# A change to a kernel

A Trainium2 kernel in raw Bass. Each change is traced through the code before it is run; then its result is given, and at the end why.

## The inputs

From the reference program:

~~~python
kernel_name = 'mk_flamingo_gated_d1_seqx_r4_f0c29f'
~~~

The reference program's inputs, by name, type and shape:

~~~text
x: float32 [64, 128, 512]
ctx_2048: float32 [64, 128, 512]
g_xattn: float32 [1]
g_ffn: float32 [1]
L0_xattn_Wh: float32 [4, 128, 128]
L0_xattn_wg_w: float32 [512, 512]
L0_xattn_wo_w: float32 [512, 512]
L0_xattn_gn_gamma: float32 [512]
L0_xattn_gn_beta: float32 [512]
L0_ffn_gate_w: float32 [1408, 512]
L0_ffn_up_w: float32 [1408, 512]
L0_ffn_down_w: float32 [512, 1408]
L0_ffn_gate_s: float32 [1408]
L0_ffn_up_s: float32 [1408]
L0_ffn_down_s: float32 [512]
~~~

## The kernel

This version passes the check below. Parts that the changes do not touch are left out, as marked.

~~~python
import numpy as np
import concourse.bass as bass
from concourse import mybir
from contextlib import ExitStack
B, S, D, H, HD, NI = 64, 128, 512, 4, 128, 11
# ... lines 6 to 18 stand in the diff
    + ["ad", "ahi", "alo", "flag", "vlo", "vlop", "wolo", "y1", "y2", "wy", "wylo", "wyb", "x2b", "x1", "st2", "mv2", "xn2", "ds", "h", "hlo"]
    + ["oe", "of"])
# ... lines 21 to 23 left out
    def wait_ge(self, name, value):
        if self.seen.get(name, 0) < value:
            self.seen[name] = value
            self.engine.wait_ge(self.s[name], value)
# ... lines 28 to 36 stand in the diff
        p.wait_ge("h", 11 * g + j + 1)
    else:
        p.wait_ge("oe", 4 * g + j - 11 + 1)
def gated_layer(nc, x, ctx_t, wh, wh_t, wg, wo, gate_t, up_t, down_t, cols, rows, decay, eye, out):
    f32, f32r, u32, i32 = mybir.dt.float32, mybir.dt.float32r, mybir.dt.uint32, mybir.dt.int32
    ALU = mybir.AluOpType
    ACT = mybir.ActivationFunctionType
    AX = mybir.AxisListType
    stack = ExitStack()
    with stack:
        def sb(name, shape, dt=f32):
# ... lines 48 to 69 stand in the diff
            return v.rearrange(f"p ({' '.join(names)} n) -> p {' '.join(names)} n", **dims)
        xnt = [[part(16 * b + 8 * i, 512, k=4) for i in range(2)] for b in range(2)]
        whs = part(32, 128, q=2, h=4)
        zt = part(36, 512, q=2, h=4)
        ct = [[part(52 + 16 * b + 8 * i, 512, h=4) for i in range(2)] for b in range(2)]
        def wh_and_z(q, h, b):
            at = 8192 + 512 * q + 128 * h
            apart = 1024 + 1536 * q + 384 * h + 128 * b
            return reg[:, at:at + 2 * apart].rearrange("p (a n) -> p a n", a=2)[:, :, 0:128]
        hid = [part(22 * i, 512, i=NI) for i in range(2)]
        vs_later = [part(52 + 4 * i, 512, b=2) for i in range(2)]
# ... lines 81 to 93 stand in the diff
        tg = sb("tg", [128, 2])
        st = sb("st", [128, 4, 6])
        mv = sb("mv", [128, 8, 2])
        rs = sb("rs", [128, 8])
# ... lines 98 to 110 stand in the diff
        ptb = stack.enter_context(nc.psum_tensor("ptb", [128, 4, 128], f32))
        pyb = stack.enter_context(nc.psum_tensor("pyb", [128, 512], f32))
        pz = [po[:, i, :, :].rearrange("p a n -> p (a n)") for i in range(2)]
        v_s = nc.dram_tensor("v_scratch", [128, B, D], f32, kind="Internal").ap()
        w_s = nc.dram_tensor("w_scratch", [128, B, D], f32, kind="Internal").ap()
        gate_s = nc.dram_tensor("gate_scratch", [D, INTER], f32, kind="Internal").ap()
        up_s = nc.dram_tensor("up_scratch", [D, INTER], f32, kind="Internal").ap()
# ... lines 118 to 123 stand in the diff
        ct_v = ctx_t.rearrange("(h p) n -> p h n", p=128)
        down_flat = down_t.rearrange("(p a) n -> p (a n)", p=128)
        wo_v = wo.rearrange("(k p) n -> p k n", p=128)
# ... lines 127 to 132 stand in the diff
            return {1: of_ps(1, 0), 2: of_ps(1, 1), 3: pyb[:, :].rearrange("p (k n) -> p k n", k=4)}.get(t, ptb[:, :, :])
# ... lines 134 to 141 left out
        def py(t):
            if t in (1, 3):
                return banks[0]
            return ptb[:, :, :].rearrange("p k n -> p (k n)") if t % 2 else pyb[:, :]
# ... lines 146 to 158 left out
        def _(e):
# ... lines 160 to 174 left out
            def v_store(t):
                p.wait_ge("vev", t + 1)
                e.dma_start(v_s[:, t, :], tmp[:, 2 + t % 2, :]).then_inc(s[f"vst{t % 2}"], 16)
            def w_store(t):
                p.wait_ge("wev", t + 1)
# ... lines 180 to 186 stand in the diff
                if q >= 4:
                    p.wait_ge("vlop", q - 3)
                elif q:
                    p.wait_ge("vlo", q)
                else:
                    p.wait_ge("ctlo", ctl(NG - 1, 3))
                p.wait_ge("vst0", 16 * (q + 1))
                p.wait_ge("vst1", 16 * (q + 1))
                e.dma_start(raw[:, 0:2, :], v_s[:, 2 * q:2 * q + 2, :]).then_inc(s["vld"], 16)
# ... lines 196 to 215 left out
            def residual(q):
                p.wait_ge(f"x1s{q % 2}", 16 * (q // 2 + 1))
                if q >= 2:
                    p.wait_ge(f"out{q % 2}", 16 * (q // 2))
                else:
                    p.wait_ge("wolo", 4)
                    p.wait_ge("alo", 1)
                e.dma_start(xr[:, 4 + 2 * (q % 2):6 + 2 * (q % 2), :], x1_s[:, 2 * q:2 * q + 2, :]).then_inc(s[f"res{q % 2}"], 16)
            def out_store(q):
                p.wait_ge("of", 2 * q + 2)
                e.dma_start(out_v[:, 2 * q:2 * q + 2, :], xr[:, 4 + 2 * (q % 2):6 + 2 * (q % 2), :]).then_inc(s[f"out{q % 2}"], 16)
            def wy_out(t):
                p.wait_ge("wyb", t - 3)
                if t >= 6:
                    p.wait_ge("wyl", 64 * (t // 2 - 2))
                e.dma_start(wy_s[t % 2], tbuf[:, t % 2, :]).then_inc(s[f"wys{t % 2}"], 16)
# ... lines 232 to 237 stand in the diff
                    to = dst[32 * a:32 * a + 32, :, :].rearrange("r c (x j) -> r c x j", j=32)
                    e.dma_start(to, src[a]).then_inc(s[name], 16)
# ... lines 240 to 259 left out
            e.dma_start(tmp[:, :, :], wg.rearrange("(k p) n -> p k n", p=128)).then_inc(s["wgr"], 16)
            x_load(3)
            e.dma_start(colsb[:, :], cols).then_inc(s["cols"], 16)
# ... lines 263 to 278 stand in the diff
                    v_store(4 * g)
                    v_store(4 * g + 1)
                    p.wait_ge("xn", 63)
                    e.dma_start(xr[:, 4:7, :], wo_v[:, 0:3, :]).then_inc(s["wor"], 16)
# ... lines 283 to 306 left out
                w_store(4 * g + (2 if g < NG - 2 else 1))
                if 9 <= g < 13:
                    low_load(g - 1, 0)
# ... lines 310 to 316 stand in the diff
            v_load(2)
# ... lines 318 to 322 left out
            w_load(4)
# ... lines 324 to 336 stand in the diff
                    if step == 0 and g == 0:
                        x1_store(0)
                        x1_store(1)
# ... lines 340 to 345 stand in the diff
                            x1_store(q)
                        if piece == 3:
# ... lines 348 to 355 stand in the diff
                                w_load(2 * q + 3)
# ... lines 357 to 368 stand in the diff
            e.dma_start(out_v[:, B - 1, :], xr[:, 7, :]).then_inc(s["out1"], 16)
# ... lines 370 to 373 left out
        def _(e):
# ... lines 375 to 428 left out
            def x2_pair_hi(q):
                p.wait_ge("x2l", 64 * (q - 1))
                p.wait_ge("um", 11 * (q // 2))
                e.copy(x2_pair(q, 0), turned[1][:, :, :]).then_inc(s["tb2h"])
# ... lines 433 to 438 stand in the diff
                if m >= 3:
                    p.wait_ge("hlo", m - 2)
# ... lines 441 to 506 left out
# ... lines 507 to 527 stand in the diff
# ... lines 528 to 554 left out
            def v_acc(t):
                p.wait_ge("vev", t + 1)
                if t:
                    p.wait_ge("acc", t)
# ... lines 559 to 575 stand in the diff
            def wo_lo(k):
                p.wait_ge("wohi", k + 1)
                p.wait_ge("v", B)
                e.tensor_tensor(wos[1][k], wo_from(k), f(wos[0][k]), ALU.subtract).then_inc(s["wolo"])
# ... lines 580 to 619 left out
                e.scalar_tensor_tensor(xr[:, t % 4, :], py(t), tg[:, 0:1], xr[:, t % 4, :], ALU.mult, ALU.add).then_inc(s["x1"])
# ... lines 621 to 637 left out
                e.tensor_tensor(x2_to(t, 1), bank_y(t), f(x2_to(t, 0)), ALU.subtract).then_inc(s["tb2e"])
            def x2_blocks(t):
                p.wait_ge("xn2", t + 1)
                if t >= 6:
                    p.wait_ge("x2s", 16 * (t // 2 - 2))
                e.transpose(xbuf[:, t % 2, :], xn[:, t % 2, :]).then_inc(s["x2b"])
# ... lines 644 to 649 stand in the diff
                p.wait_ge("um", m + 1)
# ... lines 651 to 661 stand in the diff
                e.tensor_tensor(xr[:, 4 + t % 4, :], xr[:, 4 + t % 4, :], yb, ALU.add).then_inc(s["of"])
# ... lines 663 to 682 left out
            for g in range(NG):
# ... lines 684 to 717 left out
# ... lines 718 to 724 stand in the diff
# ... lines 725 to 727 left out
# ... lines 728 to 737 stand in the diff
            e.tensor_tensor(xr[:, 7, :].rearrange("p (h n) -> p h n", h=4), acc,
                            xr[:, 3, :].rearrange("p (h n) -> p h n", h=4), ALU.mult).then_inc(s["ad"])
            p.wait_ge("ad", 1)
            e.scalar_tensor_tensor(xr[:, 7, :], xr[:, 7, :], -1.0, xr[:, 7, :], ALU.mult, ALU.max).then_inc(s["ad"])
# ... lines 742 to 788 left out
            e.tensor_scalar(ds, ds, tg[:, 1:2], None, ALU.mult).then_inc(s["ds"])
            y_stats(4)
# ... lines 791 to 797 stand in the diff
                    if step == 0 and g:
# ... lines 799 to 804 stand in the diff
                            x2_blocks(t + 1)
                        if piece == 10:
# ... lines 807 to 817 left out
                    for q, piece in pieces(15 * g + step):
                        t = 2 * q
                        if piece == 9:
                            x1(t)
# ... lines 822 to 831 stand in the diff
            p = Program(e, s)
            powers = [0]
            def power(dst, var, eps, name):
                e.tensor_scalar(dst, var, eps, None, ALU.add).then_inc(s["eps"])
# ... lines 836 to 847 left out
            def ct_split(g, h):
# ... lines 849 to 852 left out
                e.tensor_copy(hi, raw[:, h, :]).then_inc(s["cthi"])
                p.wait_ge("cthi", ctl(g, h))
                e.tensor_tensor(lo, raw[:, h, :], f(hi), ALU.subtract).then_inc(s["ctlo"])
            def v_pair_lo(q):
                p.wait_ge("vhi", q + 1)
                e.tensor_tensor(vs_of(q)[1], raw[:, 0:2, :], f(vs_of(q)[0]), ALU.subtract).then_inc(s["vlop"])
# ... lines 859 to 869 stand in the diff
# ... lines 870 to 874 left out
            for g in range(NG - 1):
# ... lines 876 to 887 left out
# ... lines 888 to 893 stand in the diff
# ... lines 894 to 897 left out
# ... lines 898 to 917 stand in the diff
            def three(dst, lhs, rhs, k, n):
                for i, (a, b) in enumerate(((0, 0), (0, 1), (1, 0))):
                    last = e.matmul(dst, lhs[a], rhs[b], start=(k == 0 and i == 0), stop=(k == n - 1 and i == 2))
                return last
            def four(bank, src):
                for k in range(4):
                    last = e.transpose(bank[:, k, :], src[:, 128 * k:128 * k + 128], ident[:, :])
# ... lines 925 to 968 left out
            def o(q):
# ... lines 970 to 973 left out
                for h in range(4):
                    last = three(po[:, h // 2, :, 128 * (h % 2):128 * (h % 2) + 128], [a[:, h, :] for a in a_parts],
# ... lines 976 to 994 left out
            def wo_mm(t, ks):
                if 0 in ks:
                    p.wait_ge(*(("tbwe", t + 1) if t < 4 else ("wylo", t // 2 - 1)))
                    p.wait_ge("wolo", 4)
                    p.wait_ge(*{0: ("wev", LATE), 1: ("vev", B), 4: ("x1", 3), 5: ("tb2e", 4)}.get(t, ("x1", t - 1)))
                for k in ks:
# ... lines 1001 to 1020 stand in the diff
                if n >= 2:
                    slot_free(p, n - 2)
                for which, (wt, name) in enumerate(((gate, "gm"), (up, "um"))):
                    for k in range(4):
                        last = product(exact, banks[2 * (n % 2) + which], wt[:, k, 128 * j:128 * j + 128],
                                       [x2t[0][:, k, :], x2t[1][:, k, :]], k, 4, True)
                    last.then_inc(s[name])
            def down_mm(exact, g, t):
                n = 15 * g + 11 + t
                sl = slice(128 * t, 128 * t + 128)
                slot_free(p, n - 2)
                p.wait_ge("hlo", 11 * g + 10)
                if g == 0:
                    p.wait_ge("dld", 16)
# ... lines 1035 to 1044 stand in the diff
                                o(q)
                            if piece == 9:
# ... lines 1047 to 1055 left out
            for h in range(4):
                last = e.matmul(pz[0][:, 128 * h:128 * h + 128], wt[:, h, :], wt[:, h, :], start=True, stop=True)
# ... lines 1058 to 1150 left out
        gamma=L0_xattn_gn_gamma, beta=L0_xattn_gn_beta, gw=L0_ffn_gate_w, uw=L0_ffn_up_w, dw=L0_ffn_down_w,
# ... lines 1152 to 1175 left out
~~~

## The check

Each version is built for the chip and then run in the instruction-level simulator with its race detector on. The run must end, and the outputs must be finite and agree with the reference within bounds. A version can fail by a data race, a semaphore race, a deadlock, NaN or inf, wrong values, a read of memory that it has not written, or a refusal by the build. The simulator fills memory that was never written with NaN and refuses most reads of bytes that still belong to an earlier tile.

## Change 1, to the kernel above

~~~diff
--- before.py
+++ after.py
@@ -6,13 +6,18 @@
 INTER = NI * 128
 NG = B // 4
 LATE = B - 4
+NS = 8
+NP = (NG - NS) // 2
 SEMAPHORES = (
     ["xf", "eye", "whr", "whr2", "wgr", "cols", "rows", "dec", "wor", "wor3", "dld", "outb", "lowld", "vld"]
     + [f"xl{i}" for i in range(4)]
     + [f"{name}{i}" for name in ("ct", "vst", "wst", "wl", "xa", "x1s", "res", "out") for i in range(2)]
     + ["wys0", "wys1", "wyl", "x2s", "x2l"]
-    + [f"scr{c}" for c in range(12)] + [f"wld{c}" for c in range(8)]
-    + ["ones", "eps", "rs", "rs2", "cthi", "ctlo"]
+    + ["scr0", "scr1", "wld0", "wld1"]
+    + ["ones", "eps", "rs", "rs2", "cthi", "ctlo", "sadd", "p15"]
+    + ["wq0", "wq1", "wq2", "sst", "gst"]
+    + ["p1", "p2", "p3", "p4", "p5", "p6", "p7", "p1c", "p5c", "sa", "sb", "oph", "hsh"]
+    + ["sand", "opt", "opl", "hsl", "u2", "c12", "c21", "c22", "ha", "hb"]
     + ["G", "tbx", "tbw", "tb2", "z", "v", "w", "lows", "o", "wo", "gm", "um", "dn"]
     + ["tbxh", "tbwh", "tb2h", "Ghi", "whhi", "cthf", "zhi", "wghi", "vev", "wev", "vhi", "wohi", "tg", "si", "hhi"]
     + ["st", "mv", "xn", "tbxe", "tbwe", "tb2e", "Glo", "whlo", "ctlf", "zlo", "wglo", "acc", "and", "low", "lowm"]
@@ -28,9 +33,12 @@
 def ctl(g, h):
     return 4 * g + h - 1
 def first_step(q):
-    return 15 * (q - 3) // 4 + 1 if q > 2 else -2
+    return 7 * (q - 3) // 2 + 1 if q > 2 else -2
 def pieces(n):
     return [(q, n - first_step(q)) for q in range(2, B // 2) if 0 <= n - first_step(q) <= 12]
+def split_parts(t):
+    n, i = divmod(t - 4 * NS, 8)
+    return 9 * n + i + 2
 def slot_free(p, n):
     g, j = divmod(n, 15)
     if j < 11:
@@ -48,22 +56,29 @@
             return stack.enter_context(nc.sbuf_tensor(name, shape, dt))
         def f(ap):
             return ap.bitcast(f32)
-        gate = sb("gate", [128, 4, INTER], f32r)
-        up = sb("up", [128, 4, INTER], f32r)
+        at = {}
+        def placed(name, shape, dt=f32):
+            at[name] = -(-nc.sbuf_base // 32) * 32
+            return sb(name, shape, dt)
+        def over(name, base, kib, shape, dt=f32):
+            return nc.alloc_sbuf_tensor_at(name, shape, dt, offset=at[base] + int(1024 * kib))
+        gate = placed("gate", [128, 4, INTER], f32r)
+        up = placed("up", [128, 4, INTER], f32r)
         xreg = sb("xreg", [128, NI * 512], f32r)
         wgs = [xreg[:, 2048 * i:2048 * i + 2048].rearrange("p (k n) -> p k n", k=4) for i in range(2)]
         gs_ = [xreg[:, 4096 + 512 * i:4608 + 512 * i].rearrange("p (h n) -> p h n", h=4) for i in range(2)]
         g4 = [xreg[:, 4096 + 512 * i:4608 + 512 * i] for i in range(2)]
-        misc = sb("misc", [128, 1216])
+        misc = placed("misc", [128, 1216])
         acc = misc[:, 0:512].rearrange("p (h n) -> p h n", h=4)
         stg = misc[:, 512:1216]
         tbuf = misc[:, 0:1024].rearrange("p (t n) -> p t n", t=2)
-        turned = [sb(f"turned{i}", [128, 4, 256]) for i in range(2)]
-        xbuf = sb("xbuf", [128, 2, 512])
+        wyt = [placed(f"wyt{i}", [128, 4, 256], f32r) for i in range(2)]
+        turned = [placed(f"turned{i}", [128, 4, 256]) for i in range(2)]
         down = xreg[:, 0:NI * 512].rearrange("p (i n) -> p i n", i=NI)
-        a_sb = [sb(f"a{i}", [128, 512], f32r) for i in range(2)]
+        a_sb = [placed(f"a{i}", [128, 512], f32r) for i in range(2)]
+        xbuf = placed("xbuf", [128, 2, 512])
         a_parts = [a[:, :].rearrange("p (h n) -> p h n", h=4) for a in a_sb]
-        reg = sb("reg", [128, 84 * 256], f32r)
+        reg = placed("reg", [128, 84 * 256], f32r)
         def part(kib, n, **dims):
             v = reg[:, 256 * kib:256 * kib + n * int(np.prod(list(dims.values())))]
             names = list(dims)
@@ -81,13 +96,12 @@
         x2t = [part(68 + 8 * i, 512, k=4) for i in range(2)]
         wos = [[reg[:, 256 * kib:256 * kib + 512] for kib in (60, 62, 64, 66)],
                [reg[:, 256 * kib:256 * kib + 512] for kib in (44, 46, 48, 50)]]
-        wyt = [sb(f"wyt{i}", [128, 4, 256], f32r) for i in range(2)]
         vs_first = [part(4 + 4 * i, 512, b=2) for i in range(2)]
         wyt_first = [part(2 * i, 128, k=4) for i in range(2)]
-        xr = sb("xr", [128, 8, 512])
-        xn = sb("xn", [128, 2, 512])
+        xr = placed("xr", [128, 8, 512])
+        xn = placed("xn", [128, 2, 512])
         tmp = sb("tmp", [128, 4, 512])
-        raw = sb("raw", [128, 4, 512])
+        raw = placed("raw", [128, 4, 512])
         colsb = sb("colsb", [128, 2 * NI + 2])
         rowsb = sb("rowsb", [128, 3, 512])
         ident = sb("ident", [128, 128])
@@ -98,13 +112,26 @@
         st2 = sb("st2", [128, 4, 6])
         mv2 = sb("mv2", [128, 8, 2])
         rs2 = sb("rs2", [128, 8])
-        low = sb("low", [128, 24])
         lowm = sb("lowm", [128, 1])
         ones = sb("ones", [128, 1])
         nhalf = sb("nhalf", [128, 1])
         flag = sb("flag", [1, 1], i32)
         gamma, beta, ds = rowsb[:, 0, :], rowsb[:, 1, :], rowsb[:, 2, :]
         yb = tmp[:, 3, :]
+        sums = over("sums", "wyt0", 0, [128, 6, 4, 128])
+        lowacc = over("lowacc", "wyt0", 12, [128, 768], u32)
+        units = [("gate", 4 * i) for i in range(11)] + [("reg", 68 + 4 * i) for i in range(3)]
+        oper = [[over(f"op{i}{part}", *units[2 * i + part], [128, 2, 512], f32r) for part in range(2)] for i in range(7)]
+        fa = over("fa", "reg", 44, [128, 2, 4, 256])
+        fb = over("fb", "reg", 60, [128, 2, 4, 256])
+        hall = over("hall", "reg", 0, [128, NI, 1024])
+        hsp = [[over(f"hsp{b}{part}", "wyt0", 11 * b + 5.5 * part, [128, NI, 128], f32r) for part in range(2)] for b in range(2)]
+        wbuf = [over(f"wbuf{i}", *place, [128, 2, 7, 128], f32r) for i, place in enumerate((("reg", 52), ("raw", 0), ("xr", 0)))]
+        p1b = [over(f"p1b{i}", "xn", 2 * i, [128, 512]) for i in range(2)]
+        p5b = [over(f"p5b{i}", "misc", 2 * i, [128, 512]) for i in range(2)]
+        u2b = over("u2b", "reg", 80, [128, 512])
+        c12b = over("c12b", "reg", 82, [128, 512])
+        c22b, c21b = gamma, beta
         ps = [stack.enter_context(nc.psum_tensor(f"ps{i}", [128, 4, 2, 128], f32)) for i in range(2)]
         banks = [p[:, 2 * i:2 * i + 2, :, :].rearrange("p a b n -> p (a b n)") for p in ps for i in range(2)]
         po = stack.enter_context(nc.psum_tensor("po", [128, 2, 2, 256], f32))
@@ -118,6 +145,7 @@
         down_s = nc.dram_tensor("down_scratch", [INTER, D], f32, kind="Internal").ap()
         wy_s = nc.dram_tensor("wy_scratch", [2, 128, D], f32, kind="Internal").ap()
         x2_s = nc.dram_tensor("x2_scratch", [B // 2, 2, 128, D], f32, kind="Internal").ap()
+        ws_s = nc.dram_tensor("ws_scratch", [NI, 128, 2, 7, 128], f32, kind="Internal").ap()
         x1_s = nc.dram_tensor("x1_scratch", [128, B, D], f32, kind="Internal").ap()
         x_v = x.rearrange("b s d -> s b d")
         out_v = out.rearrange("b s d -> s b d")
@@ -127,6 +155,20 @@
         chunks = ([(gate_t[128 * k:128 * k + 128, :], gate_s[128 * k:128 * k + 128, :], gate[:, k, :]) for k in range(4)]
                   + [(up_t[128 * k:128 * k + 128, :], up_s[128 * k:128 * k + 128, :], up[:, k, :]) for k in range(4)]
                   + [(down_t[352 * k:352 * k + 352, :], down_s[352 * k:352 * k + 352, :], None) for k in range(4)])
+        G1, G2, U2, S1, S2, S3, S4 = range(7)
+        A1, B2, A2, T1, T3, T2, T4 = range(7)
+        bank_p1 = [banks[1], banks[3]]
+        bank_p5 = [banks[0], banks[2]]
+        bank_p6 = pz
+        def before_split(o):
+            a1, a2, b1, b2 = fa[:, :, 0:2, :], fa[:, :, 2:4, :], fb[:, :, 0:2, :], fb[:, :, 2:4, :]
+            return {A1: a1, T1: a1, A2: a2, T4: a2, T3: b1, B2: b2, T2: b2}[o]
+        def split(o, i):
+            return oper[o][i][:, :, :].rearrange("p k (h n) -> p h k n", h=2)
+        def down_bank(t):
+            if t < 4 * NS:
+                return banks[2 * ((15 * (t // 4) + 11 + t % 4) % 2)]
+            return py(t)
         def of_ps(i, half):
             return ps[i][:, 2 * half:2 * half + 2, :, :].rearrange("p a b n -> p (a b) n")
         def bank_x(t):
@@ -180,7 +222,7 @@
                 e.dma_start(w_s[:, t, :], tmp[:, t % 2, :]).then_inc(s[f"wst{t % 2}"], 16)
             def low_load(c, half):
                 n = 2 * c + half
-                p.wait_ge("low", n)
+                p.wait_ge("and", n)
                 at = 1408 * (c - 8) + 704 * half
                 e.dma_start(stg[:, :], down_flat[:, at:at + 704]).then_inc(s["lowld"], 16)
             def v_load(q):
@@ -232,6 +274,40 @@
             def x2_out(q):
                 p.wait_ge("x2b", 2 * q - 2)
                 e.dma_start(x2_s[q].rearrange("t p n -> p t n"), xbuf[:, :, :]).then_inc(s["x2s"], 16)
+            def sums_store(u):
+                k, half = divmod(u, 2)
+                j0, j1 = ((0, 6), (6, 11))[half]
+                p.wait_ge("sadd", 4 * u + 4)
+                e.dma_start(ws_s[j0:j1, :, k, S1:S4 + 1, :].rearrange("j p o n -> p j (o n)"),
+                            sums[:, 0:j1 - j0, :, :].rearrange("p j o n -> p j (o n)")).then_inc(s["sst"], 16)
+            def weights_copy(o):
+                src, row = {G1: (gate_s, 0), G2: (gate_s, 256), U2: (up_s, 256)}[o]
+                for k in range(2):
+                    e.dma_start(ws_s[:, :, k, o, :].rearrange("j p n -> p j n"),
+                                src[row + 128 * k:row + 128 * k + 128, :].rearrange("p (j n) -> p j n", n=128)).then_inc(s["gst"], 16)
+            def weights_in(n):
+                if n < 3:
+                    p.wait_ge("sst", 64)
+                    p.wait_ge("gst", 96)
+                if n == 0:
+                    p.wait_ge("o", B // 2)
+                if n == 1:
+                    p.wait_ge("wyb", B - 4)
+                    p.wait_ge("vlop", B // 2 - 3)
+                if n == 2:
+                    p.wait_ge("x1s0", 16 * (B // 4))
+                    p.wait_ge("x1s1", 16 * (B // 4))
+                if n >= 3:
+                    p.wait_ge("p4", n - 2)
+                e.dma_start(f(wbuf[n % 3][:, :, :, :]), ws_s[n % NI]).then_inc(s[f"wq{n % 3}"], 16)
+            def pair_in(q):
+                p.wait_ge("x2s", 16 * (q - 1))
+                if q < 2 * NS + 4:
+                    p.wait_ge("wo", B)
+                else:
+                    p.wait_ge("opl", 7 * ((q - 2 * NS) // 4))
+                to = fb if q % 4 < 2 else fa
+                blocks_in(x2_s[q], to[:, q % 2, :, :], "x2l")
             def blocks_in(scratch, dst, name):
                 src = scratch.rearrange("t (u r) (c a j) -> a r c (t u) j", u=4, c=4, a=4)
                 for a in range(4):
@@ -263,16 +339,21 @@
             e.dma_start(rowsb[:, :, :], rows).then_inc(s["rows"], 16)
             for g in range(NG):
                 more = g + 1 < NG
+                if 10 <= g < 14:
+                    sums_store(g - 10)
                 if g == 0:
                     ct_load(1, 0)
                     ct_load(1, 1)
                 if g < 12:
+                    if g >= 8:
+                        p.wait_ge(f"scr{g % 2}", 16 * (g // 2))
                     src, dst, _ = chunks[g]
-                    e.dma_start(dst, src).then_inc(s[f"scr{g}"], 16)
+                    e.dma_start(dst, src).then_inc(s[f"scr{g % 2}"], 16)
                 if 1 <= g <= 8:
-                    p.wait_ge(f"scr{g - 1}", 16)
+                    p.wait_ge(f"scr{(g - 1) % 2}", 16 * ((g - 1) // 2 + 1))
+                    p.wait_ge(f"wld{(g - 1) % 2}", 16 * ((g - 1) // 2))
                     _, src, dst = chunks[g - 1]
-                    e.dma_start(f(dst), src).then_inc(s[f"wld{g - 1}"], 16)
+                    e.dma_start(f(dst), src).then_inc(s[f"wld{(g - 1) % 2}"], 16)
                 w_store(0 if g == 0 else 4 * g - (1 if more else 2))
                 if not more:
                     v_load(0)
@@ -310,7 +391,7 @@
                 if g == NG - 2:
                     p.wait_ge("xn", 60)
                     e.dma_start(xr[:, 3, :], decay).then_inc(s["dec"], 16)
-                    p.wait_ge("low", 24)
+                    p.wait_ge("and", 24)
                     e.dma_start(stg[:, 0:512], wo_v[:, 3, :]).then_inc(s["wor3"], 16)
             w_store(LATE - 1)
             x_again(1)
@@ -324,13 +405,13 @@
             w_load(5)
             w_store(LATE + 3)
             v_load(3)
-            for c in range(8, 12):
-                p.wait_ge(f"scr{c}", 16)
+            p.wait_ge("scr0", 96)
+            p.wait_ge("scr1", 96)
             p.wait_ge("w", B)
             p.wait_ge("v", B)
             p.wait_ge("ad", 1)
             e.dma_start(f(down), down_s.rearrange("(i p) n -> p i n", p=128)).then_inc(s["dld"], 16)
-            for g in range(NG):
+            for g in range(NS):
                 for step in range(15):
                     if step == 0 and g:
                         out_store(2 * g - 1)
@@ -340,6 +421,8 @@
                     if step == 4:
                         residual(2 * g)
                         residual(2 * g + 1)
+                    if g == 0 and 5 <= step < 8:
+                        weights_copy((G1, G2, U2)[step - 5])
                     for q, piece in pieces(15 * g + step):
                         if piece == 12:
                             x2_out(q)
@@ -348,8 +431,8 @@
                             wy_out(2 * q)
                             if q + 1 < B // 2:
                                 w_load(2 * q + 2)
-                            if q + 2 < B // 2:
-                                v_load(q + 2)
+                        if piece == 2 and q + 2 < B // 2:
+                            v_load(q + 2)
                         if piece == 4:
                             wy_out(2 * q + 1)
                             if q + 1 < B // 2:
@@ -357,12 +440,39 @@
                             wy_in(q)
                         if piece == 6:
                             x_again(q)
-                    if g + 1 < NG and step == (9 if g else 11):
+                    if g + 1 < NS and step == (9 if g else 11):
                         x2_in(2 * g + 2)
-                    if g + 1 < NG and step == (12 if g else 14):
+                    if g + 1 < NS and step == (12 if g else 14):
                         x2_in(2 * g + 3)
+                    if g == NS - 1:
+                        if step == 5:
+                            for q in range(4):
+                                pair_in(2 * NS + q)
+                        if step in (8, 9, 10):
+                            weights_in(step - 8)
                     if step == 13:
                         out_store(2 * g)
+            out_store(2 * NS - 1)
+            for m in range(NP):
+                q = 2 * NS + 4 * m
+                for j in range(NI):
+                    n = NI * m + j
+                    if j == 3 and m + 1 < NP:
+                        for i in range(4):
+                            pair_in(q + 4 + i)
+                    if j == 2 and m:
+                        out_store(q - 1)
+                    if j == 6:
+                        residual(q)
+                        residual(q + 1)
+                    if n and n + 2 < NI * NP:
+                        weights_in(n + 2)
+                out_store(q)
+                residual(q + 2)
+                out_store(q + 1)
+                residual(q + 3)
+                if m + 1 < NP:
+                    out_store(q + 2)
             p.wait_ge("of", B - 1)
             e.dma_start(out_v[:, B - 2, :], xr[:, 6, :]).then_inc(s["outb"], 16)
             p.wait_ge("of", B)
@@ -433,6 +543,50 @@
             def hidden_hi(m):
                 p.wait_ge("h", m + 1)
                 e.copy(hid[0][:, m % 11, :], tmp[:, m % 3, :]).then_inc(s["hhi"])
+            def operand_hi(m, k):
+                o = (A1, B2, A2, T1, T3, T2, T4)[k]
+                if k == 0 and m == 0:
+                    p.wait_ge("um", NI * NS)
+                elif k == 0:
+                    p.wait_ge("p4", NI * m)
+                if k == 0:
+                    p.wait_ge("x2l", 64 * (2 * NS + 4 * m + 2))
+                if k >= 3:
+                    p.wait_ge("opt", 4 * m + {T1: 1, T3: 2, T2: 3, T4: 4}[o])
+                e.copy(split(o, 0), before_split(o)).then_inc(s["oph"])
+            def p1_copy(n):
+                p.wait_ge("p1", n + 1)
+                if n >= 2:
+                    p.wait_ge("c21", n - 1)
+                e.copy(p1b[n % 2][:, :], bank_p1[n % 2]).then_inc(s["p1c"])
+            def p5_copy(n):
+                p.wait_ge("p5", n + 1)
+                if n >= 2:
+                    p.wait_ge("c22", n - 1)
+                e.copy(p5b[n % 2][:, :], bank_p5[n % 2]).then_inc(s["p5c"])
+            def silu_a(n):
+                p.wait_ge("p2", n + 1)
+                if n >= 2:
+                    p.wait_ge("ha", n - 1)
+                else:
+                    p.wait_ge("hlo", NI * NS)
+                e.activation(tmp[:, n % 2, :], bank_p1[n % 2], ACT.Silu, scale=colsb[:, n % NI:n % NI + 1]).then_inc(s["sa"])
+            def silu_b(n):
+                p.wait_ge("c12", n + 1)
+                if n:
+                    p.wait_ge("hb", n)
+                e.activation(tmp[:, 2, :], c12b[:, :], ACT.Silu, scale=colsb[:, n % NI:n % NI + 1]).then_inc(s["sb"])
+            def split_hi(t, i0, i1):
+                m, i = divmod(t - 4 * NS, 8)
+                p.wait_ge("hb" if i < 4 else "ha", NI * m + i1)
+                if t >= 4 * NS + 2:
+                    p.wait_ge("dn", t - 1)
+                else:
+                    p.wait_ge("wo", B)
+                    p.wait_ge("wylo", B // 2 - 2)
+                    p.wait_ge("tb2e", 2 + 2 * NS)
+                    p.wait_ge("x2s", 16 * (B // 2 - 2))
+                e.copy(hsp[t % 2][0][:, i0:i1, :], hall[:, i0:i1, 128 * i:128 * i + 128]).then_inc(s["hsh"])
             def silu(g, j):
                 m, n = 11 * g + j, 15 * g + j
                 p.wait_ge("gm", m + 1)
@@ -507,21 +661,40 @@
             x2_hi(2)
             x2_hi(3)
             v_hi(3)
-            for g in range(NG):
+            for g in range(NS):
                 for step in range(15):
                     if 1 <= step <= 11:
                         hidden_hi(11 * g + step - 1)
+                    if g + 1 < NS and step == (11 if g else 12):
+                        x2_pair_hi(2 * g + 2)
+                    if g + 1 < NS and step == (13 if g else 14):
+                        x2_pair_hi(2 * g + 3)
                     if step < 11:
                         silu(g, step)
                     for q, piece in pieces(15 * g + step):
-                        if piece == 1 and q + 1 < B // 2:
+                        if piece == 0 and q + 1 < B // 2:
                             v_hi(q + 1)
                         if piece == 6:
                             wy_pair_hi(q)
-                    if g + 1 < NG and step == (11 if g else 12):
-                        x2_pair_hi(2 * g + 2)
-                    if g + 1 < NG and step == (13 if g else 14):
-                        x2_pair_hi(2 * g + 3)
+                    if g == NS - 1 and step >= 11:
+                        for k in ((0, 1, 2), (3, 4), (5,), (6,))[step - 11]:
+                            operand_hi(0, k)
+            for m in range(NP):
+                t = 4 * NS + 8 * m
+                for j in range(NI):
+                    n = NI * m + j
+                    p1_copy(n)
+                    p5_copy(n)
+                    if j == NI - 1:
+                        split_hi(t, 0, NI - 1)
+                    silu_a(n)
+                    silu_b(n)
+                split_hi(t, NI - 1, NI)
+                for i in range(7):
+                    split_hi(t + i + 1, 0, NI)
+                    if m + 1 < NP and i < 4:
+                        for k in ((0, 1, 2), (3, 4), (5,), (6,))[i]:
+                            operand_hi(m + 1, k)
         @block.vector
         def _(e):
             p = Program(e, s)
@@ -559,17 +732,26 @@
                     e.tensor_tensor(acc, acc, ps[t % 2][:, :, 1, :], ALU.add).then_inc(s["acc"])
                 else:
                     e.tensor_copy(acc, ps[0][:, :, 1, :]).then_inc(s["acc"])
-            def low_bits(c, half):
-                n = 2 * c + half
+            checks = {"and": 0, "sand": 0}
+            def low_bits(src, name):
+                p.wait_ge("ones", 3)
+                for other, count in checks.items():
+                    p.wait_ge(other, count)
+                width = src.shape[-1]
+                e.scalar_tensor_tensor(lowacc[:, 0:width], src.bitcast(u32), 0xFFF, lowacc[:, 0:width],
+                                       ALU.bitwise_and, ALU.bitwise_or).then_inc(s[name])
+                checks[name] += 1
+            def low_weights(c, half):
                 if c < 8:
-                    src = chunks[c][2][:, 704 * half:704 * half + 704].bitcast(u32)
-                    p.wait_ge(f"wld{c}", 16)
-                else:
-                    src = stg[:, :].bitcast(u32)
-                    p.wait_ge("lowld", 16 * (n - 15))
-                e.scalar_tensor_tensor(stg[:, :].bitcast(u32), src, 0xFFF, src, ALU.bitwise_and, ALU.bitwise_or).then_inc(s["and"])
-                p.wait_ge("and", n + 1)
-                e.tensor_reduce(low[:, n:n + 1], stg[:, :].bitcast(i32), AX.X, ALU.max).then_inc(s["low"])
+                    p.wait_ge(f"wld{c % 2}", 16 * (c // 2 + 1))
+                    low_bits(chunks[c][2][:, 704 * half:704 * half + 704], "and")
+                else:
+                    p.wait_ge("lowld", 16 * (2 * c + half - 15))
+                    low_bits(stg[:, :], "and")
+            def low_sums(u, quarter):
+                p.wait_ge("sadd", 4 * u + 4)
+                n = (768, 640)[u % 2]
+                low_bits(sums[:, :, :, :].rearrange("p j o n -> p (j o n)")[:, n * quarter:n * quarter + n], "sand")
             def v_lo(q):
                 p.wait_ge("vhi", q + 1)
                 e.tensor_tensor(vs_of(q)[1], raw[:, 0:2, :], f(vs_of(q)[0]), ALU.subtract).then_inc(s["vlo"])
@@ -644,6 +826,73 @@
             def x2_pair_lo(q):
                 p.wait_ge("tb2h", q + 3)
                 e.tensor_tensor(x2_pair(q, 1), turned[1][:, :, :], f(x2_pair(q, 0)), ALU.subtract).then_inc(s["tb2e"])
+            def combine(m, k):
+                a1, a2, b1, b2 = fa[:, :, 0:2, :], fa[:, :, 2:4, :], fb[:, :, 0:2, :], fb[:, :, 2:4, :]
+                dst, x, y = ((a1, b1, a1), (b1, b2, b1), (b2, b2, a1), (a2, a2, b2))[k]
+                p.wait_ge("opl", 7 * m + (1, 1, 2, 3)[k])
+                p.wait_ge("opt", 4 * m + k)
+                p.wait_ge("x2l", 64 * (2 * NS + 4 * m + 2))
+                e.tensor_tensor(dst, x, y, ALU.subtract).then_inc(s["opt"])
+            def operand_lo(m, k):
+                o = (A1, B2, A2, T1, T3, T2, T4)[k]
+                p.wait_ge("oph", 7 * m + k + 1)
+                e.tensor_tensor(split(o, 1), before_split(o), f(split(o, 0)), ALU.subtract).then_inc(s["opl"])
+            def prepare(m, stage):
+                if stage == 0:
+                    operand_lo(m, 0)
+                    operand_lo(m, 1)
+                    operand_lo(m, 2)
+                if stage == 1:
+                    combine(m, 0)
+                    combine(m, 1)
+                if stage == 2:
+                    operand_lo(m, 3)
+                    operand_lo(m, 4)
+                    combine(m, 2)
+                if stage == 3:
+                    operand_lo(m, 5)
+                    combine(m, 3)
+                    operand_lo(m, 6)
+            def u2(n):
+                p.wait_ge("p6", n + 1)
+                p.wait_ge("p1c", n + 1)
+                if n:
+                    p.wait_ge("c12", n)
+                else:
+                    p.wait_ge("um", NI * NS)
+                e.tensor_tensor(u2b[:, :], bank_p6[n % 2], p1b[n % 2][:, :], ALU.add).then_inc(s["u2"])
+            def c12(n):
+                p.wait_ge("p3", n + 1)
+                p.wait_ge("u2", n + 1)
+                if n:
+                    p.wait_ge("sb", n)
+                e.tensor_tensor(c12b[:, :], bank_p5[n % 2], u2b[:, :], ALU.add).then_inc(s["c12"])
+            def c22(n):
+                p.wait_ge("p7", n + 1)
+                p.wait_ge("p15", n + 1)
+                if n:
+                    p.wait_ge("hb", n)
+                e.tensor_tensor(c22b, bank_p6[n % 2], p5b[n % 2][:, :], ALU.add).then_inc(s["c22"])
+            def c21(n):
+                p.wait_ge("p4", n + 1)
+                if n:
+                    p.wait_ge("ha", n)
+                e.tensor_tensor(c21b, bank_p6[n % 2], p1b[n % 2][:, :], ALU.add).then_inc(s["c21"])
+            def hidden_of(n, src, gates, half, name):
+                j = n % NI
+                e.scalar_tensor_tensor(hall[:, j, 512 * half:512 * half + 512], src, colsb[:, NI + j:NI + j + 1], gates,
+                                       ALU.mult, ALU.mult).then_inc(s[name])
+            def hidden_b(n):
+                p.wait_ge("c22", n + 1)
+                p.wait_ge("sb", n + 1)
+                if n % NI == 0:
+                    p.wait_ge("dn", 4 * NS + 8 * (n // NI))
+                    p.wait_ge("hsl", 9 * (n // NI))
+                hidden_of(n, c22b, tmp[:, 2, :], 0, "hb")
+            def hidden_a(n):
+                p.wait_ge("c21", n + 1)
+                p.wait_ge("sa", n + 1)
+                hidden_of(n, c21b, tmp[:, n % 2, :], 1, "ha")
             def hidden(g, j):
                 m, n = 11 * g + j, 15 * g + j
                 p.wait_ge("si", m + 1)
@@ -651,11 +900,10 @@
                 e.scalar_tensor_tensor(tmp[:, m % 3, :], banks[2 * (n % 2) + 1], colsb[:, NI + j:NI + j + 1], tmp[:, m % 3, :],
                                        ALU.mult, ALU.mult).then_inc(s["h"])
             def finish(t):
-                g, j = divmod(t, 4)
                 p.wait_ge("dn", t + 1)
                 p.wait_ge("ds", 1)
                 p.wait_ge(*yb_read[0])
-                e.tensor_tensor(yb, banks[2 * ((15 * g + 11 + j) % 2)], ds, ALU.mult).then_inc(s["oe"])
+                e.tensor_tensor(yb, down_bank(t), ds, ALU.mult).then_inc(s["oe"])
                 yb_read[0] = ("of", t + 1)
                 p.wait_ge("oe", t + 1)
                 p.wait_ge(f"res{t // 2 % 2}", 16 * (t // 4 + 1))
@@ -718,7 +966,10 @@
                 xt_lo(n + 2)
                 norm(n + 3)
                 if 2 <= g < 14:
-                    low_bits(g - 2, 0)
+                    low_weights(g - 2, 0)
+                if 10 <= g < 14:
+                    low_sums(g - 10, 0)
+                    low_sums(g - 10, 1)
                 if n + 4 < B:
                     stats(n + 4)
                 v_acc(4 * g + 3)
@@ -728,10 +979,14 @@
                 if n + 5 < B:
                     stats(n + 5)
                 if 2 <= g < 14:
-                    low_bits(g - 2, 1)
+                    low_weights(g - 2, 1)
+                if 10 <= g < 14:
+                    low_sums(g - 10, 2)
+                    low_sums(g - 10, 3)
                 if g == NG - 2:
-                    p.wait_ge("low", 24)
-                    e.tensor_reduce(lowm[:, :], low[:, :], AX.X, ALU.max).then_inc(s["lowm"])
+                    p.wait_ge("and", 24)
+                    p.wait_ge("sand", 16)
+                    e.tensor_reduce(lowm[:, :], lowacc[:, :].bitcast(i32), AX.X, ALU.max).then_inc(s["lowm"])
             p.wait_ge("acc", B)
             p.wait_ge("dec", 16)
             p.wait_ge("xn", B)
@@ -791,7 +1046,7 @@
             y_scaled(4)
             y_stats(5)
             y_scaled(5)
-            for g in range(NG):
+            for g in range(NS):
                 for step in range(15):
                     if 1 <= step <= 11:
                         hidden(g, step - 1)
@@ -799,6 +1054,12 @@
                         finish(4 * g - 1)
                     if step >= 12:
                         finish(4 * g + step - 12)
+                    if g + 1 < NS and step == (11 if g else 12):
+                        x2_pair_lo(2 * g + 2)
+                    if g + 1 < NS and step == (13 if g else 14):
+                        x2_pair_lo(2 * g + 3)
+                    if g == NS - 1 and step >= 11:
+                        prepare(0, step - 11)
                     for q, piece in pieces(15 * g + step):
                         t = 2 * q
                         if piece == 11:
@@ -822,10 +1083,25 @@
                             stats2(t)
                             x1(t + 1)
                             stats2(t + 1)
-                    if g + 1 < NG and step == (11 if g else 12):
-                        x2_pair_lo(2 * g + 2)
-                    if g + 1 < NG and step == 14:
-                        x2_pair_lo(2 * g + 3)
+            for m in range(NP):
+                t = 4 * NS + 8 * m
+                finish(t - 1)
+                for j in range(NI):
+                    n = NI * m + j
+                    if j:
+                        c21(n - 1)
+                    u2(n)
+                    if j:
+                        hidden_a(n - 1)
+                    c12(n)
+                    c22(n)
+                    hidden_b(n)
+                c21(n)
+                hidden_a(n)
+                for i in range(7):
+                    if m + 1 < NP and i < 4:
+                        prepare(m + 1, i)
+                    finish(t + i)
             finish(B - 1)
         @block.gpsimd
         def _(e):
@@ -859,11 +1135,37 @@
             def wy_pair_lo(q):
                 p.wait_ge("tbwh", q + 3)
                 e.tensor_tensor(wyt[1][:, :, :], turned[0][:, :, :], f(wyt[0][:, :, :]), ALU.subtract).then_inc(s["wylo"])
+            def weight_sums(u):
+                k, half = divmod(u, 2)
+                cols = (slice(0, 768), slice(768, INTER))[half]
+                g1, g2, u1, u2 = [f(w[:, i, cols]).rearrange("p (j n) -> p j n", n=128)
+                                  for w, i in ((gate, k), (gate, 2 + k), (up, k), (up, 2 + k))]
+                to = [sums[:, 0:(6, 5)[half], o, :] for o in range(4)]
+                p.wait_ge("wld0", 64)
+                p.wait_ge("wld1", 64)
+                p.wait_ge("sst", 16 * u)
+                p.wait_ge("sand", 4 * u)
+                e.tensor_tensor(to[0], u1, u2, ALU.add).then_inc(s["sadd"])
+                p.wait_ge("sadd", 4 * u + 1)
+                e.tensor_tensor(to[1], to[0], g1, ALU.subtract).then_inc(s["sadd"])
+                e.tensor_tensor(to[2], g1, u1, ALU.subtract).then_inc(s["sadd"])
+                p.wait_ge("sadd", 4 * u + 2)
+                e.tensor_tensor(to[3], g2, to[1], ALU.subtract).then_inc(s["sadd"])
+            def p15(n):
+                p.wait_ge("p1c", n + 1)
+                p.wait_ge("p5c", n + 1)
+                e.tensor_tensor(p5b[n % 2][:, :], p5b[n % 2][:, :], p1b[n % 2][:, :], ALU.add).then_inc(s["p15"])
+            def split_lo(t, i0, i1):
+                p.wait_ge("hsh", split_parts(t) - (1 if i1 < NI else 0))
+                i = t % 8
+                e.tensor_tensor(hsp[t % 2][1][:, i0:i1, :], hall[:, i0:i1, 128 * i:128 * i + 128],
+                                f(hsp[t % 2][0][:, i0:i1, :]), ALU.subtract).then_inc(s["hsl"])
             def hidden_lo(m):
                 p.wait_ge("hhi", m + 1)
                 e.tensor_tensor(hid[1][:, m % 11, :], tmp[:, m % 3, :], f(hid[0][:, m % 11, :]), ALU.subtract).then_inc(s["hlo"])
             e.memset(ones[:, :], 1.0).then_inc(s["ones"])
             e.memset(nhalf[:, :], -0.5).then_inc(s["ones"])
+            e.memset(lowacc[:, :], 0).then_inc(s["ones"])
             p.wait_ge("ones", 2)
             rstd(0)
             rstd(1)
@@ -888,6 +1190,8 @@
                 if n + 5 < B:
                     rstd(n + 5)
                 ct_split(g + 1, 3)
+                if 9 <= g < 13:
+                    weight_sums(g - 9)
             y_rstd(0)
             y_rstd(1)
             y_rstd(2)
@@ -898,20 +1202,29 @@
             rstd2(3)
             y_rstd(4)
             y_rstd(5)
-            for g in range(NG):
+            v_pair_lo(3)
+            for g in range(NS):
                 for step in range(15):
                     if 1 <= step <= 11:
                         hidden_lo(11 * g + step - 1)
                     for q, piece in pieces(15 * g + step):
                         if piece in (0, 1):
                             y_rstd(2 * q + piece)
-                        if piece == 2 and q + 1 < B // 2:
+                        if piece == 1 and q + 1 < B // 2:
                             v_pair_lo(q + 1)
                         if piece == 7:
                             wy_pair_lo(q)
                         if piece == 9:
                             rstd2(2 * q)
                             rstd2(2 * q + 1)
+            for m in range(NP):
+                t = 4 * NS + 8 * m
+                for j in range(NI):
+                    p15(NI * m + j)
+                split_lo(t, 0, NI - 1)
+                split_lo(t, NI - 1, NI)
+                for i in range(1, 8):
+                    split_lo(t + i, 0, NI)
         @block.tensor
         def _(e):
             p = Program(e, s)
@@ -1001,20 +1314,20 @@
                     last = three(py(t), [q[:, k, :] for q in wyt_of(t)], [q[k] for q in wos], k, 4)
                 if 3 in ks:
                     last.then_inc(s["wo"])
-            def product(exact, dst, lhs, rhs, k, n, left):
+            def product(exact, dst, lhs, rhs, k, n, left, sums=False):
                 act, wt = (rhs, lhs) if left else (lhs, rhs)
                 pairs = [(wt, act[0]), (wt, act[1])] if exact else [(f(wt), f(act[0])), (wt, act[1])]
                 for i, (a, b) in enumerate(pairs):
                     l, r = (a, b) if left else (b, a)
-                    last = e.matmul(dst, l, r, start=(k == 0 and i == 0), stop=(k == n - 1 and i == 1))
+                    last = e.matmul(dst, l, r, start=(k == 0 and i == 0), stop=(k == n - 1 and i == 1), skip_group_check=sums)
                 return last
             def up_mm(exact, g, j):
                 n = 15 * g + j
                 if j == 0:
                     p.wait_ge("tb2e", 2 * g + 4)
                     if g == 0:
-                        for c in range(8):
-                            p.wait_ge(f"wld{c}", 16)
+                        p.wait_ge("wld0", 64)
+                        p.wait_ge("wld1", 64)
                         p.wait_ge("wev", B)
                         p.wait_ge("acc", B)
                         p.wait_ge("flag", 1)
@@ -1035,10 +1348,72 @@
                 for i in range(NI):
                     if i == NI - 1:
                         p.wait_ge("hlo", 11 * g + 11)
-                    last = product(exact, banks[2 * (n % 2)], [hid[0][:, i, sl], hid[1][:, i, sl]], down[:, i, :], i, NI, False)
+                    last = product(exact, down_bank(4 * g + t), [hid[0][:, i, sl], hid[1][:, i, sl]], down[:, i, :], i, NI, False)
+                last.then_inc(s["dn"])
+            def seven(exact, n):
+                m, j = divmod(n, NI)
+                w = wbuf[n % 3]
+                p1, p5, p6 = bank_p1[n % 2], bank_p5[n % 2], bank_p6[n % 2]
+                def add(dst, weight, o, k, total, w=w):
+                    for kt in range(2):
+                        last = product(exact, dst, w[:, kt, weight, :], [oper[o][i][:, kt, :] for i in range(2)], k + kt, total, True, True)
+                    return last
+                def p4(n):
+                    p.wait_ge("c22", n + 1)
+                    p.wait_ge("opl", 7 * (n // NI) + 7)
+                    add(bank_p6[n % 2], U2, T4, 4, 6, wbuf[n % 3]).then_inc(s["p4"])
+                p.wait_ge(f"wq{n % 3}", 16 * (n // 3 + 1))
+                if n >= 2:
+                    p.wait_ge("sa", n - 1)
+                else:
+                    p.wait_ge("h", NI * NS)
+                if j == 0:
+                    p.wait_ge("opl", 7 * m + 1)
+                add(p1, G1, A1, 0, 2).then_inc(s["p1"])
+                if n >= 2:
+                    p.wait_ge("c12", n - 1)
+                else:
+                    p.wait_ge("oe", 4 * NS - 1 + n)
+                if j == 0:
+                    p.wait_ge("opl", 7 * m + 4)
+                add(p5, S1, T1, 0, 2).then_inc(s["p5"])
+                if j:
+                    p4(n - 1)
+                if n >= 2:
+                    p.wait_ge("c21", n - 1)
+                else:
+                    p.wait_ge("y1", B)
+                if j == 0:
+                    p.wait_ge("opl", 7 * m + 6)
+                add(p6, S2, T2, 0, 2).then_inc(s["p6"])
+                p.wait_ge("p1c", n + 1)
+                add(p1, G2, A2, 2, 4).then_inc(s["p2"])
+                p.wait_ge("p5c", n + 1)
+                add(p5, S4, B2, 2, 4).then_inc(s["p3"])
+                p.wait_ge("u2", n + 1)
+                add(p6, S3, T3, 2, 4).then_inc(s["p7"])
+                if j == NI - 1:
+                    p4(n)
+            def down_of(exact, t):
+                if t < 4 * NS + 2:
+                    p.wait_ge("x1", B)
+                else:
+                    p.wait_ge("oe", t - 1)
+                p.wait_ge("hsl", split_parts(t) - (0 if t % 8 else 1))
+                for i in range(NI):
+                    if i == NI - 1:
+                        p.wait_ge("hsl", split_parts(t))
+                    last = product(exact, down_bank(t), [hsp[t % 2][0][:, i, :], hsp[t % 2][1][:, i, :]], down[:, i, :], i, NI, False)
                 last.then_inc(s["dn"])
             def ffn(exact):
-                for g in range(NG):
+                first_groups(exact)
+                for m in range(NP):
+                    for j in range(NI):
+                        seven(exact, NI * m + j)
+                    for t in range(4 * NS + 8 * m, 4 * NS + 8 * m + 8):
+                        down_of(exact, t)
+            def first_groups(exact):
+                for g in range(NS):
                     for step in range(15):
                         for q, piece in pieces(15 * g + step):
                             if piece == 0:
~~~

### Trace

1. The diff in order.
   - Constants: NS = 8, NP = 4. Semaphores are added, and `scr`/`wld` become two each. `first_step` becomes 7*(q-3)//2+1.
   - SBUF: `placed`/`over` lay `sums`, `lowacc`, `oper`, `fa`, `fb`, `hall`, `hsp`, `wbuf`, `p1b`, `p5b`, `u2b` and `c12b` over older buffers. `gamma` and `beta` become `c22b` and `c21b`.
   - Banks: `banks[1,3]`, `banks[0,2]` and `pz` hold the products. `down_bank` is new.
   - Sync: chunk waits, `sums_store`, `weights_copy`, `weights_in`, `pair_in`, eight groups, then an NP loop with its own stores and residuals.
   - Scalar: operand, P1, P5, silu and split copies.
   - Vector: `low_bits` accumulates; `combine`, `u2`, `c12`, `c22`, `c21`, hidden parts; `finish` reads `down_bank`.
   - GpSimd: `weight_sums`, `p15`, `split_lo`, memset of `lowacc`.
   - Tensor: `seven`, `down_of`, `first_groups`.

2. Overlay sizes. gate and up are 4*1408*4 = 22528 bytes each, so units 0 to 40 of 4 KiB fill 44 KiB. From `wyt0`: wyt 8, turned 8, a 4, xbuf 4 = 24 KiB; `hsp` takes 22. In `reg`: hall 0–44, fa 44–52, wbuf0 52–59, fb 60–68, operands 68–80, u2b 80–82, c12b 82–84. All fit. wbuf2 takes 7 KiB of `xr` rows 0–3 while residuals use rows 4–7, so they are disjoint.

3. Shared `scr` and `wld`. Can chunks 0 and 2 be in flight on scr0 together? At g=1 sync waits scr0 >= 16 before chunk 2 goes out at g=2. At g=8 it waits 64, at g=11 scr1 >= 80, and finally 96 on both. `wld` waits for its predecessor of the same parity. No count can be met by mixed increments.

4. Low bits. `lowacc` is zeroed by the third `ones` increment, and `low_bits` waits 3. Each update waits on both earlier counts. Widths 704, 768 and 640 fit 768. Totals are 24 `and` and 4*4 = 16 `sand`, as the final reduce waits. `low_load` waits `and` n, so the previous stg read is over.

5. Weight sums. S1 = U1+U2, S2 = S1-G1, S3 = G1-U1, S4 = G2-S2. Half 1 has 640 columns = 5 tiles. The `sst` and `sand` waits guard reuse up to u=3. After `sums_store(3)`, which reads 10 KiB from `wyt0`, does anything wait for `sst` 64 before wyt and turned[0] are rewritten? The only such wait is in `weights_in`, at g=7; `wy_in(2)` comes at group 0 step 2. No wait on `sst` orders that pair. The Trainium skill says a completed later descriptor means earlier ones on that engine's queue have finished reading, which softens it. This stays a possible race.

6. Algebra. `combine` gives T1 = b1-a1, T3 = b2-b1, T2 = b2-T1, T4 = a2-T2. Then gate of a = P1+P2; c12 = P5+P3+P1+P6; c22 = P6+P7+(P5+P1); c21 = P6+P7+P4+P1. These are Winograd's forms with T4's sign turned. fb holds pairs q%4 < 2, matching half 0 from `hidden_b`. Values agree.

7. PSUM. n=0 writes banks[0] after oe >= 31, so finish(30) is over: t=30 uses (15*7+11+2)%2 = 0. n=1 waits 32, covering t=31 in banks[2]. Each product starts only in its own bank, and the skill says `first_mm` clears one bank's bits. Reads of a partial sum are fenced: `p1c` before p2, `p5c` before p3, `u2` before p7, `c22` before p4.

8. Seven-product cycle. Tensor n: p1, p5, p4(n-1) on c22(n-1), p6 on c21(n-2), then p2, p3, p7. Vector runs c21(n-1), u2(n), hidden_a(n-1), c12, c22, hidden_b. Scalar runs p1 copy, p5 copy, silu_a, silu_b. Every wait points to an earlier item for n = 0, 1, 11. At j=10 `split_hi(t,0,10)` needs hb of 11m+10, made in the preceding trip. `weights_in(n+2)` waits p4 >= n, so buffer (n+2)%3 is free.

9. Old readers of reused bytes. `operand_hi(0,0)` waits um 88; `pair_in` waits wo 64; `split_hi` for t=32 waits wo, wylo 30, tb2e 18, x2s 480; `hidden_b` waits dn 32. x2l for m=0 is 64*18, exactly pairs 2 to 19. Those close.

10. v pipeline shift. With first_step(2) = -2, step 0 is piece 2, so pieces 0 and 1 of q=2 never run; `v_hi(3)` was already explicit and `v_pair_lo(3)` is added. vlop totals 29 = B//2-3. It closes.

11. Output stores. The group loop stores q = 0..14, and `out_store(2 * NS - 1)` stores 15. For m=0, q=16: the tail stores 16, 17 and, under `if m + 1 < NP:`, 18; m=1 at j=2 stores `q - 1` = 19. For m=2, q=24: 24, 25, 26; then m=3 stores 27 at j=2. For m=3, q=28: the tail issues out_store(28), residual(30), out_store(29), residual(31), and since 4 < 4 is false, `out_store(q + 2)` = out_store(30) is not issued. Do the closing lines cover it? They store `B - 2` = 62 and `B - 1` = 63 only. In the old loop g=15 step 13 gave `out_store(2 * g)` = 30. So rows 60 and 61 never reach `out`.

12. Consequence. out0 receives even q = 0..28: 15 stores, 240. It formerly reached 256. out1 receives q = 1..29 plus row 63: 256. The lines after the last store, 370 to 373, are left out and unchanged. Any closing wait for the full 256 on out0 cannot be met, and sync hangs. Without such a wait, two output rows stay unwritten and read as NaN. Residual(30) waits out0 >= 240, which is met, so nothing earlier stops.

13. Weighing. The missing store of pair 30 is certain on every schedule; the `sst` pair in step 5 is only possible. A separate `outb` for row 62, beside out0 and out1, fits a final drain that counts out0 to 256, so the likeliest first sign is a hang at the end, with NaN in rows 60 and 61 next.

Verdict before the run: it deadlocks (chance of passing: 6 in 100).

### Result

The version deadlocked.

~~~text
DeadlockException: Deadlock detected!
simulate(): machine quiescent with 5 timeline(s) still parked — deadlock:
  The program has branches, so an instruction said to be still to come may never run.
  Core 0: SP is stuck at I-1741 (EventSemaphore, just after kernel.py:479): s_out0 (Sem132) is 240 and must be >= 256. Everything found on this core that adds to it has run; SP I-1728 (DMACopy, kernel.py:268) is the last in program order.
  Core 0: PL is stuck at I-23935 (EventSemaphore, just after kernel.py:1161): barrier_Pool_Activation_PE_DVE_SP_gather (Sem96) is 3 and must be >= 4. SP I-23932 (Drain, just after kernel.py:479) would add 1, but comes 2 instructions after I-1741, where SP is stuck.
  Core 0: DVE is stuck at I-23931 (EventSemaphore, just after kernel.py:910): barrier_Pool_Activation_PE_DVE_SP_release (Sem97) is 0 and must be >= 1. PL I-23936 (EventSemaphore) would add 4, but comes 1 instruction after I-23935, where PL is stuck.
  Core 0: ACT is stuck at I-23927 (EventSemaphore, just after kernel.py:589): barrier_Pool_Activation_PE_DVE_SP_release (Sem97) is 0 and must be >= 1. PL I-23936 (EventSemaphore) would add 4, but comes 1 instruction after I-23935, where PL is stuck.
  Core 0: PE is stuck at I-23929 (EventSemaphore, just after kernel.py:1322): barrier_Pool_Activation_PE_DVE_SP_release (Sem97) is 0 and must be >= 1. PL I-23936 (EventSemaphore) would add 4, but comes 1 instruction after I-23935, where PL is stuck.
~~~

## Trying a fix

Steps 11 and 12 found this: SP waits for s_out0 >= 256 and holds 240, because `if m + 1 < NP:` drops the store of pair 30. The repair must issue that store for m = 3 too. Step 5 found no `sst` wait between the last sums store and group 0; that wait is added as well.

~~~diff
--- before.py
+++ after.py
@@ -412,4 +412,5 @@
             p.wait_ge("ad", 1)
             e.dma_start(f(down), down_s.rearrange("(i p) n -> p i n", p=128)).then_inc(s["dld"], 16)
+            p.wait_ge("sst", 64)
             for g in range(NS):
                 for step in range(15):
@@ -472,6 +473,5 @@
                 out_store(q + 1)
                 residual(q + 3)
-                if m + 1 < NP:
-                    out_store(q + 2)
+                out_store(q + 2)
             p.wait_ge("of", B - 1)
             e.dma_start(out_v[:, B - 2, :], xr[:, 6, :]).then_inc(s["outb"], 16)
~~~

Pair 30 waits for `of` 62, which needs only residual(30), already issued. Its store brings out0 to 256 and fills rows 60 and 61; rows 62 and 63 keep their own stores. All four `sums_store` calls precede the new `sst` wait, so it can be met. The remaining risk is a value fault that the deadlock hid: the outputs of the new product form have not yet been compared with the reference. Chance of passing: 84 in 100.

The patched version passed the check.

The run confirms that the unconditional store ends the deadlock and that the values agree; it was not run on a chip. It cures the fault. The `sst` wait was not tested alone, holds SP earlier than `weights_in` did, and whether it precedes every rewrite rests partly on left-out lines. The forecast's "needs only residual(30)" is false: `finish` also waits for `dn` and `ds`.

## Why change 1 failed

The deciding rule, that a wait needs increments that are actually issued, comes from the code and the message. Before the change one group loop stored pairs 0 to 30, and its last trip reached pair 30 at step 13 without a condition; the closing lines stored rows 62 and 63, which are pair 31. A chip would be harmed too: the same increment is never issued, and the Trainium skill's debugging page lists an unsatisfiable semaphore wait as a cause of hangs. Not run there.

The trace in hindsight. Step 11 decided it, by running the tail for m = 3, and the total in step 12 holds.

Step 12's final wait for 256 rested on left-out lines, and the message confirmed it. Of the two signs it offered, the hang is the one that came. Step 5's doubt about `sums_store(3)` got no support from the runs: the first had executed both DMAs before it stopped on the deadlock and named no race, and the patched version adds a wait there. Within one ring a later write comes after an earlier read, but ring order alone orders nothing across the engines over which these packets may be spread.

To carry over. When a loop tail defers or conditions its last stores, list every store index of the final trip, and compare each completion semaphore's total with the total that the unchanged end of the kernel expects.
